# Parameter names of the per-step bodies in the propagation phase (sync, GpSimd, vector and tensor queues)

A Trainium2 kernel in raw Bass, reviewed for correctness before it was run.

## The reference

~~~python
import numpy as np
import jax
import jax.numpy as jnp
def _softmax(x, axis=-1):
    return jax.nn.softmax(x, axis=axis)
def _gelu(x):
    return jax.nn.gelu(x, approximate=True)
def _silu(x):
    return jax.nn.silu(x)
def _sigmoid(x):
    return jax.nn.sigmoid(x)
def _layernorm(x, axis=-1, eps=1e-05):
    m = jnp.mean(x, axis=axis, keepdims=True)
    v = jnp.var(x, axis=axis, keepdims=True)
    return (x - m) / jnp.sqrt(v + eps)
def _scatter_add(tgt, idx, src, axis=0):
    return tgt.at[idx].add(src)
def _segment_sum(src, seg, n):
    return jax.ops.segment_sum(src, seg, n)
kernel_name = 'mk_gnn_resnorm_d2_gnn_r32_db1ccd'
def setup_inputs(seed: int=0):
    np.random.seed(seed)
    _w = jnp.asarray
    def _rec_inputs():
        import jax
        import jax.numpy as jnp
        _gk = jax.random.key(seed)
        x = -0.0005121 + 1.001 * jax.random.normal(jax.random.fold_in(_gk, 1), (50000, 64), jnp.float32)
        src = jax.random.randint(jax.random.fold_in(_gk, 2), (50000,), 0, 50000, jnp.int32)
        dst = jax.random.randint(jax.random.fold_in(_gk, 3), (50000,), 0, 50000, jnp.int32)
        _o = jnp.argsort(dst, stable=True)
        src = src[_o]
        dst = dst[_o]
        edge_attr_32 = -5.3897e-05 + 0.999841 * jax.random.normal(jax.random.fold_in(_gk, 12), (50000, 32), jnp.float32)
        edge_weight = jax.random.uniform(jax.random.fold_in(_gk, 13), (50000,), jnp.float32, 0.0, 0.999999)
        return (x, src, dst, edge_attr_32, edge_weight)
    x, src, dst, edge_attr_32, edge_weight = _rec_inputs()
    def _L0_gnn_setup():
        import jax, jax.numpy as jnp
        import numpy as np
        ALPHA = 0.1
        K = 10
        N_NODES = 50000
        N_EDGES = 25000
        D_FEAT = 64
        key = jax.random.key(seed)
        k1, k2, k3, k4 = jax.random.split(key, 4)
        x = jax.random.normal(k1, (N_NODES, D_FEAT), dtype=jnp.float32)
        edge_src = jax.random.randint(k2, (N_EDGES,), 0, N_NODES, dtype=jnp.int32)
        edge_dst = jax.random.randint(k3, (N_EDGES,), 0, N_NODES, dtype=jnp.int32)
        edge_weight = jax.random.uniform(k4, (N_EDGES,), dtype=jnp.float32)
        return {'x': x, 'edge_src': edge_src, 'edge_dst': edge_dst, 'edge_weight': edge_weight}
    _L0_gnn_all = _L0_gnn_setup()
    _L0_gnn_in = {k: v for k, v in _L0_gnn_all.items() if k in ()}
    del _L0_gnn_all
    def _L1_gnn_setup():
        import jax, jax.numpy as jnp
        import numpy as np
        N_NODES = 50000
        N_EDGES = 25000
        D_NODE = 64
        D_EDGE = 32
        MSG_FEATS = [128, 64]
        NODE_FEATS = [128, 64]
        LN_EPS = 1e-06
        def _he_normal(key, fan_in, fan_out):
            std = np.sqrt(2.0 / fan_in).astype(np.float32)
            return jax.random.normal(key, (fan_in, fan_out), jnp.float32) * std
        def _layernorm(x, g, b):
            m = jnp.mean(x, axis=-1, keepdims=True)
            v = jnp.mean(jnp.square(x - m), axis=-1, keepdims=True)
            return (x - m) * jax.lax.rsqrt(v + LN_EPS) * g + b
        def _mlp(x, layers):
            for W, b, g, beta in layers:
                x = _layernorm(jax.nn.relu(x @ W + b), g, beta)
            return x
        key = jax.random.key(seed)
        ks = jax.random.split(key, 8)
        inp = {}
        inp['nodes'] = jax.random.normal(ks[0], (N_NODES, D_NODE), jnp.float32)
        inp['edges'] = jax.random.normal(ks[1], (N_EDGES, D_EDGE), jnp.float32)
        inp['senders'] = jax.random.randint(ks[2], (N_EDGES,), 0, N_NODES)
        inp['receivers'] = jax.random.randint(ks[3], (N_EDGES,), 0, N_NODES)
        inp['eps'] = jax.random.normal(ks[4], (1,), jnp.float32) * 0.1
        def make_mlp(k, in_dim, feats, prefix):
            kk = jax.random.split(k, len(feats))
            d = in_dim
            for i, (ki, f) in enumerate(zip(kk, feats)):
                inp[f'{prefix}_W{i}'] = _he_normal(ki, d, f)
                inp[f'{prefix}_b{i}'] = jnp.zeros((f,), jnp.float32)
                inp[f'{prefix}_g{i}'] = jnp.ones((f,), jnp.float32)
                inp[f'{prefix}_beta{i}'] = jnp.zeros((f,), jnp.float32)
                d = f
        make_mlp(ks[5], D_NODE, MSG_FEATS, 'self')
        make_mlp(ks[6], D_NODE + D_EDGE, MSG_FEATS, 'msg')
        make_mlp(ks[7], MSG_FEATS[-1], NODE_FEATS, 'node')
        return inp
    _L1_gnn_all = _L1_gnn_setup()
    _L1_gnn_in = {k: v for k, v in _L1_gnn_all.items() if k in ('eps', 'self_W0', 'self_b0', 'self_g0', 'self_beta0', 'self_W1', 'self_b1', 'self_g1', 'self_beta1', 'msg_W0', 'msg_b0', 'msg_g0', 'msg_beta0', 'msg_W1', 'msg_b1', 'msg_g1', 'msg_beta1', 'node_W0', 'node_b0', 'node_g0', 'node_beta0', 'node_W1', 'node_b1', 'node_g1', 'node_beta1')}
    del _L1_gnn_all
    return {'x': x, 'src': src, 'dst': dst, 'edge_attr_32': edge_attr_32, 'edge_weight': edge_weight, 'L1_gnn_eps': _L1_gnn_in['eps'], 'L1_gnn_self_W0': _L1_gnn_in['self_W0'], 'L1_gnn_self_b0': _L1_gnn_in['self_b0'], 'L1_gnn_self_g0': _L1_gnn_in['self_g0'], 'L1_gnn_self_beta0': _L1_gnn_in['self_beta0'], 'L1_gnn_self_W1': _L1_gnn_in['self_W1'], 'L1_gnn_self_b1': _L1_gnn_in['self_b1'], 'L1_gnn_self_g1': _L1_gnn_in['self_g1'], 'L1_gnn_self_beta1': _L1_gnn_in['self_beta1'], 'L1_gnn_msg_W0': _L1_gnn_in['msg_W0'], 'L1_gnn_msg_b0': _L1_gnn_in['msg_b0'], 'L1_gnn_msg_g0': _L1_gnn_in['msg_g0'], 'L1_gnn_msg_beta0': _L1_gnn_in['msg_beta0'], 'L1_gnn_msg_W1': _L1_gnn_in['msg_W1'], 'L1_gnn_msg_b1': _L1_gnn_in['msg_b1'], 'L1_gnn_msg_g1': _L1_gnn_in['msg_g1'], 'L1_gnn_msg_beta1': _L1_gnn_in['msg_beta1'], 'L1_gnn_node_W0': _L1_gnn_in['node_W0'], 'L1_gnn_node_b0': _L1_gnn_in['node_b0'], 'L1_gnn_node_g0': _L1_gnn_in['node_g0'], 'L1_gnn_node_beta0': _L1_gnn_in['node_beta0'], 'L1_gnn_node_W1': _L1_gnn_in['node_W1'], 'L1_gnn_node_b1': _L1_gnn_in['node_b1'], 'L1_gnn_node_g1': _L1_gnn_in['node_g1'], 'L1_gnn_node_beta1': _L1_gnn_in['node_beta1']}
def reference(x, src, dst, edge_attr_32, edge_weight, L1_gnn_eps, L1_gnn_self_W0, L1_gnn_self_b0, L1_gnn_self_g0, L1_gnn_self_beta0, L1_gnn_self_W1, L1_gnn_self_b1, L1_gnn_self_g1, L1_gnn_self_beta1, L1_gnn_msg_W0, L1_gnn_msg_b0, L1_gnn_msg_g0, L1_gnn_msg_beta0, L1_gnn_msg_W1, L1_gnn_msg_b1, L1_gnn_msg_g1, L1_gnn_msg_beta1, L1_gnn_node_W0, L1_gnn_node_b0, L1_gnn_node_g0, L1_gnn_node_beta0, L1_gnn_node_W1, L1_gnn_node_b1, L1_gnn_node_g1, L1_gnn_node_beta1):
    import jax
    import jax.numpy as jnp
    def _L0_gnn_ref(x, edge_src, edge_dst, edge_weight):
        import jax, jax.numpy as jnp
        import numpy as np
        ALPHA = 0.1
        K = 10
        N_NODES = 50000
        N_EDGES = 25000
        D_FEAT = 64
        def step(h, _):
            msgs = h[edge_src] * edge_weight[:, None]
            agg = jax.ops.segment_sum(msgs, edge_dst, num_segments=N_NODES)
            h_new = (1.0 - ALPHA) * agg + ALPHA * x
            return (h_new, None)
        h, _ = jax.lax.scan(step, x, None, length=K)
        return h
    def _L1_gnn_ref(nodes, edges, senders, receivers, eps, self_W0, self_b0, self_g0, self_beta0, self_W1, self_b1, self_g1, self_beta1, msg_W0, msg_b0, msg_g0, msg_beta0, msg_W1, msg_b1, msg_g1, msg_beta1, node_W0, node_b0, node_g0, node_beta0, node_W1, node_b1, node_g1, node_beta1):
        import jax, jax.numpy as jnp
        import numpy as np
        N_NODES = 50000
        N_EDGES = 25000
        D_NODE = 64
        D_EDGE = 32
        MSG_FEATS = [128, 64]
        NODE_FEATS = [128, 64]
        LN_EPS = 1e-06
        def _he_normal(key, fan_in, fan_out):
            std = np.sqrt(2.0 / fan_in).astype(np.float32)
            return jax.random.normal(key, (fan_in, fan_out), jnp.float32) * std
        def _layernorm(x, g, b):
            m = jnp.mean(x, axis=-1, keepdims=True)
            v = jnp.mean(jnp.square(x - m), axis=-1, keepdims=True)
            return (x - m) * jax.lax.rsqrt(v + LN_EPS) * g + b
        def _mlp(x, layers):
            for W, b, g, beta in layers:
                x = _layernorm(jax.nn.relu(x @ W + b), g, beta)
            return x
        s = jnp.concatenate([senders, receivers], axis=0)
        r = jnp.concatenate([receivers, senders], axis=0)
        e = jnp.concatenate([edges, edges], axis=0)
        self_layers = [(self_W0, self_b0, self_g0, self_beta0), (self_W1, self_b1, self_g1, self_beta1)]
        msg_layers = [(msg_W0, msg_b0, msg_g0, msg_beta0), (msg_W1, msg_b1, msg_g1, msg_beta1)]
        node_layers = [(node_W0, node_b0, node_g0, node_beta0), (node_W1, node_b1, node_g1, node_beta1)]
        h_nodes = _mlp(nodes, self_layers)
        msg_in = jnp.concatenate([nodes[s], e], axis=-1)
        messages = _mlp(msg_in, msg_layers)
        aggr = jax.ops.segment_sum(messages, r, num_segments=N_NODES)
        return _mlp(h_nodes + eps * h_nodes + aggr, node_layers)
    x = _layernorm(x + _L0_gnn_ref(x, src, dst, edge_weight), axis=-1)
    x = _layernorm(x + _L1_gnn_ref(x, edge_attr_32, src, dst, L1_gnn_eps, L1_gnn_self_W0, L1_gnn_self_b0, L1_gnn_self_g0, L1_gnn_self_beta0, L1_gnn_self_W1, L1_gnn_self_b1, L1_gnn_self_g1, L1_gnn_self_beta1, L1_gnn_msg_W0, L1_gnn_msg_b0, L1_gnn_msg_g0, L1_gnn_msg_beta0, L1_gnn_msg_W1, L1_gnn_msg_b1, L1_gnn_msg_g1, L1_gnn_msg_beta1, L1_gnn_node_W0, L1_gnn_node_b0, L1_gnn_node_g0, L1_gnn_node_beta0, L1_gnn_node_W1, L1_gnn_node_b1, L1_gnn_node_g1, L1_gnn_node_beta1), axis=-1)
    return x
_drawn_inputs = setup_inputs
def setup_inputs(seed=0):
    import zlib
    import numpy as np
    out = dict(_drawn_inputs(seed))
    spreads = {'L1_gnn_self_b0': (0.0, 0.1),
     'L1_gnn_self_g0': (1.0, 0.2),
     'L1_gnn_self_beta0': (0.0, 0.1),
     'L1_gnn_self_b1': (0.0, 0.1),
     'L1_gnn_self_g1': (1.0, 0.2),
     'L1_gnn_self_beta1': (0.0, 0.1),
     'L1_gnn_msg_b0': (0.0, 0.1),
     'L1_gnn_msg_g0': (1.0, 0.2),
     'L1_gnn_msg_beta0': (0.0, 0.1),
     'L1_gnn_msg_b1': (0.0, 0.1),
     'L1_gnn_msg_g1': (1.0, 0.2),
     'L1_gnn_msg_beta1': (0.0, 0.1),
     'L1_gnn_node_b0': (0.0, 0.1),
     'L1_gnn_node_g0': (1.0, 0.2),
     'L1_gnn_node_beta0': (0.0, 0.1),
     'L1_gnn_node_b1': (0.0, 0.1),
     'L1_gnn_node_g1': (1.0, 0.2),
     'L1_gnn_node_beta1': (0.0, 0.1)}
    factors = {}
    for name, (base, spread) in spreads.items():
        noise = np.random.default_rng([zlib.crc32(name.encode()), seed]).standard_normal(out[name].shape)
        drawn = base * np.exp(spread * noise) if base else spread * noise
        out[name] = jnp.asarray(drawn.astype(out[name].dtype))
    for name, factor in factors.items():
        out[name] = (out[name] * factor).astype(out[name].dtype)
    return out
~~~

## The kernel before

This version passed the check below.

Parts that the change does not touch are left out, as marked.

~~~python
import numpy as np
import concourse.bass as bass
from concourse import mybir
from contextlib import ExitStack
N = 50000
E = 50000
D = 64
DE = 32
H = 128
P = 128
T = 392
NP = P * T
FULL = N // T
REST = N - FULL * T
PAD_ID = NP - 1
U = 28
GROUPS = T // U
PAIRS = GROUPS // 2
ZROW = NP
TRASH = NP
K_STEPS = 10
ALPHA = 0.1
XD = D + 1
BIG = 1 << 22
Q = 4
ROUNDS = T // Q
TAILS = REST // (2 * Q)
assert REST % (2 * Q) == 0
NS = 3
EPS_MLP = 1e-6
EPS_OUT = 1e-5
MLPS = ("msg", "self", "node")
def build_program(nc, A, out):
    fp32, i32 = mybir.dt.float32, mybir.dt.int32
    ALU, ACT, AX = mybir.AluOpType, mybir.ActivationFunctionType, mybir.AxisListType
    OFF = bass.IndirectOffsetOnAxis
    ds = bass.ds
    def dram(name, shape, dt=fp32):
        return nc.dram_tensor(name, shape, dt).ap()
    xa = dram("xa", [NP, XD])
    run_sums = [dram(f"run_sums{i}", [NP + P, D]) for i in range(2)]
    msg_sums = dram("msg_sums", [NP + P, D])
    x1 = dram("x1", [NP, D])
# ... lines 44 to 56 left out
    xa_g, x1_g, self_g, ea_g = grid(xa), grid(x1), grid(h_self), grid(edge_attr)
    run_g = [grid(t[0:NP, :]) for t in run_sums]
    msg_g, agg_g = grid(msg_sums[0:NP, :]), grid(aggr_src[0:NP, :])
    xa_flat = xa.rearrange("n (d o) -> (n d) o", o=1)
    out_g = out[0:FULL * T, :].rearrange("(p t) d -> p t d", t=T)
    ctx = ExitStack()
    with ctx:
        ctx.enter_context(nc.allow_non_contiguous_dma(reason="a column of indices beside the rows, and the partitions' next ids"))
        def sb(name, shape, dt=fp32):
            return ctx.enter_context(nc.sbuf_tensor(name, shape, dt))
        def pb(name, shape, dt=fp32):
            return ctx.enter_context(nc.psum_tensor(name, shape, dt))
        def sem(name):
            return ctx.enter_context(nc.semaphore(name))
# ... lines 71 to 96 left out
        WG_STEPS = 17
# ... lines 98 to 110 left out
        idx_out = [sb(f"idx_out{b}", [P, U], i32) for b in range(2)]
        sums = [sb(f"sums{b}", [P, U, D]) for b in range(2)]
        c_mean = sb("c_mean", [P, U])
        c_sq = sb("c_sq", [P, U])
        c_sd = sb("c_sd", [P, U])
        c_rs = sb("c_rs", [P, U])
        KIN = {"msg": D + DE, "self": D, "node": D}
# ... lines 118 to 166 left out
        (const_pads, const_zeros, const_all, prep, ids_ready, zrow_ready, graph_ready, in_loaded, weights_loaded,
# ... lines 168 to 172 left out
         e_res, f_sum, f_mean, f_cen, f_sq, f_var, f_sd, f_rs, f_out, src_slot_ready, pool_passed, pe_passed, sp_passed) = [sem(n) for n in names]
        (lp_written, idx_loaded, gathered, sums_stored, idx_saved, x_loaded, x1_stored, m_idx, m_rows, m_got,
         m_add_loaded, msum_stored, self_stored, e_idx_loaded, e_loaded, e_x1_loaded, e_gathered, out_stored, tail_stored) = [
            [sem(f"{n}{b}") for b in range(2)] for n in
            ("lp_written idx_loaded gathered sums_stored idx_saved x_loaded x1_stored m_idx m_rows m_got "
             "m_add_loaded msum_stored self_stored e_idx_loaded e_loaded e_x1_loaded e_gathered out_stored tail_stored").split()]
        block = ctx.enter_context(nc.Block())
        def per_step(eng, body):
            with eng.Fori(0, (K_STEPS - 2) // 2) as pair:
                body(2 * pair + 1, 0, 1)
                body(2 * pair + 2, 1, 0)
            body(K_STEPS - 1, 0, 1)
        LAST = 1
        C_OPS = 7
# ... lines 187 to 197 left out
        def _(sp):
# ... lines 199 to 202 left out
            sp.dma_start(dst_t[0:FULL - 1, T:T + 1],
                         A["dst"][T:FULL * T].rearrange("(p t) -> p t", t=T)[:, 0:1]).then_inc(in_loaded, 16)
            sp.dma_start(dst_t[FULL - 1:FULL, T:T + 1],
                         A["dst"][FULL * T:FULL * T + 1].rearrange("(p t) -> p t", p=1)).then_inc(in_loaded, 16)
            sp.wait_ge(zrow_ready, 1)
            sp.dma_start(xa_g[:, :, D:XD].bitcast(i32), node_row_t[:, :].unsqueeze(2)).then_inc(xa_ready, 16)
            sp.dma_start(xa[0:N, 0:D], A["x"][:, :]).then_inc(xa_ready, 16)
            sp.wait_ge(const_zeros, 1)
            sp.dma_start(xa[N:N + P, 0:D], zeros[:, 0:D]).then_inc(xa_ready, 16)
            sp.dma_start(xa[N + P:NP, 0:D], zeros[0:NP - N - P, 0:D]).then_inc(xa_ready, 16)
            for t in (*run_sums, msg_sums, aggr_src):
                sp.dma_start(t[NP:NP + P, :], zeros[:, 0:D]).then_inc(copied, 16)
            sp.wait_ge(ids_ready, 1)
            sp.dma_start(line(src_ids), src_t[:, :]).then_inc(ids_written, 16)
            sp.dma_start(line(dst_ids), dst_t[:, 0:T]).then_inc(ids_written, 16)
            sp.dma_start(line(src_vals), src_f[:, :]).then_inc(ids_written, 16)
            sp.wait_ge(ids_written, 48)
            for b in range(2):
                sp.dma_start(idx[b][:, :], line(src_ids)[:, b * U:(b + 1) * U]).then_inc(idx_loaded[b], 16)
            sp.dma_start(edge_attr[0:E, :].rearrange("(a b) d -> a (b d)", b=25),
                         A["edge_attr_32"].rearrange("(a b) d -> a (b d)", b=25)).then_inc(copied, 16)
            sp.dma_start(edge_attr[N:N + P, :], zeros[:, 0:DE]).then_inc(copied, 16)
            sp.dma_start(edge_attr[N + P:NP, :], zeros[0:NP - N - P, 0:DE]).then_inc(copied, 16)
            for g in range(GROUPS):
                sp.dma_start(agg_g[:, g * U:(g + 1) * U, :],
                             zeros[:, :].rearrange("p (u d) -> p u d", d=D)).then_inc(copied, 16)
            for b in range(2):
                sp.wait_ge(lp_written[b], 16 * U * PAIRS)
            sp.dma_start(node_row_t[:, :].unsqueeze(2), xa_g[:, :, D:XD].bitcast(i32)).then_inc(nodes_loaded, 16)
            sp.wait_ge(nodes_loaded, 16)
            sp.dma_start(line(node_rows), node_row_t[:, :]).then_inc(node_rows_written, 16)
            sp.wait_ge(before_kept, GROUPS + 1)
            sp.dma_start(line(add_rows), add_row_t[:, :]).then_inc(add_rows_written, 16)
            def fill_idx(s, i, b, source):
                sp.wait_ge(gathered[b], 16 * U * (PAIRS * s + i))
                sp.dma_start(idx[b][:, :], line(source)[:, ds((2 * i + b) * U, U)]).then_inc(idx_loaded[b], 16)
            def pass0_out(i, b):
                sp.wait_ge(scanned, U * (2 * i + b + 1))
                sp.dma_start(run_g[0][:, ds((2 * i + b) * U, U), :], sums[b][:, :, :]).then_inc(sums_stored[b], 16)
                sp.wait_ge(scaled0, 3 * (2 * i + b) + 1)
                sp.sem_inc(sp_passed, 1)
                sp.dma_start(line(in_rows)[:, ds((2 * i + b) * U, U)], idx_out[b][:, :]).then_inc(idx_saved[b], 16)
            with sp.Fori(1, PAIRS) as i:
                for b in range(2):
                    fill_idx(0, i, b, src_ids)
                    pass0_out(i - 1, b)
            for b in range(2):
                pass0_out(PAIRS - 1, b)
            for b in range(2):
                sp.wait_ge(idx_saved[b], 16 * PAIRS)
            def one_step(s, read, write):
                for b in range(2):
                    sp.wait_ge(gathered[b], 16 * U * PAIRS * s)
                    sp.dma_start(idx[b][:, :], line(in_rows)[:, b * U:(b + 1) * U]).then_inc(idx_loaded[b], 16)
                def store(i, b):
                    sp.wait_ge(scanned, T * s + U * (2 * i + b + 1))
                    sp.dma_start(run_g[write][:, ds((2 * i + b) * U, U), :], sums[b][:, :, :]).then_inc(sums_stored[b], 16)
                with sp.Fori(1, PAIRS) as i:
                    for b in range(2):
                        fill_idx(s, i, b, in_rows)
                        store(i - 1, b)
                for b in range(2):
                    store(PAIRS - 1, b)
            per_step(sp, one_step)
            sp.wait_ge(node_rows_written, 16)
            def load_x(i, b):
                sp.dma_start(xrow[b], xa_g[:, ds((2 * i + b) * U, U), 0:D]).then_inc(x_loaded[b], 16)
            def store_x1(i, b):
                sp.wait_ge(c_step, C_OPS * (2 * i + b + 1))
                sp.dma_start(x1_g[:, ds((2 * i + b) * U, U), :], sums[b][:, :, :]).then_inc(x1_stored[b], 16)
            for b in range(2):
                sp.wait_ge(gathered[b], 16 * U * PAIRS * K_STEPS)
                sp.dma_start(idx[b][:, :], line(node_rows)[:, b * U:(b + 1) * U]).then_inc(idx_loaded[b], 16)
                load_x(0, b)
            with sp.Fori(1, PAIRS) as i:
                for b in range(2):
                    fill_idx(K_STEPS, i, b, node_rows)
                    store_x1(i - 1, b)
                    load_x(i, b)
            for b in range(2):
                store_x1(PAIRS - 1, b)
            for b in range(2):
                sp.wait_ge(x1_stored[b], 16 * PAIRS)
            sp.wait_ge(ids_written, 48)
            sp.wait_ge(add_rows_written, 16)
            sp.wait_ge(copied, 16 * (4 + 3 + GROUPS))
            def msg_round(i, b, r):
                first = isinstance(r, int)
                if not first:
                    sp.wait_ge(m_got[b], 16 * 2 * Q * i)
                sp.dma_start(m_src[b][:, :], line(src_ids)[:, ds(r * Q, Q)]).then_inc(m_idx[b], 16)
                sp.dma_start(m_dst[b][:, :], line(dst_ids)[:, ds(r * Q, Q)]).then_inc(m_idx[b], 16)
                if not first:
                    sp.wait_ge(t_done, NS * (r - 1))
                    sp.wait_ge(eq_ready, r - 1)
                for t in range(2):
                    sp.dma_start(x_in[b][t][:, :, D:D + DE], ea_g[:, ds(r * Q, Q), :]).then_inc(m_rows[b], 16)
                sp.dma_start(x_in[b][2], x1_g[:, ds(r * Q, Q), :]).then_inc(m_rows[b], 16)
                sp.dma_start(m_val[b][:, :], line(src_vals)[:, ds(r * Q, Q)]).then_inc(m_rows[b], 16)
                if not (isinstance(r, int) and r == 0):
                    msg_out(r - 1, 1 - b, first)
            def msg_out(r, b, first):
                if not first:
                    sp.wait_ge(adds_done, 16 * Q * (r - 1))
                sp.dma_start(m_add[b][:, :], line(add_rows)[:, ds(r * Q, Q)]).then_inc(m_add_loaded[b], 16)
                sp.wait_ge(scanned, T * K_STEPS + Q * (r + 1))
                sp.dma_start(msg_g[:, ds(r * Q, Q), :], msum[b]).then_inc(msum_stored[b], 16)
# ... lines 310 to 359 left out
        def _(pool):
# ... lines 361 to 369 left out
            nc.gpsimd.memset(ones[:, :], 1.0).then_inc(const_all, 1)
            nc.gpsimd.memset(mean_h[:, :], 1.0 / H).then_inc(const_all, 1)
            nc.gpsimd.memset(eps_mlp[:, :], EPS_MLP).then_inc(const_all, 1)
            nc.gpsimd.memset(eps_out[:, :], EPS_OUT).then_inc(const_all, 1)
            nc.gpsimd.memset(sums[1][:, :, :], 0.0).then_inc(const_all, 1)
            pool.wait_ge(const_all, 9)
            nc.gpsimd.affine_select(out=ident[:, :], in_=ident[:, :], compare_op=ALU.not_equal, fill=1.0,
                                    base=0, pattern=[[-1, P]], channel_multiplier=1).then_inc(const_all, 1)
            nc.gpsimd.affine_select(out=upper[:, :], in_=ones[:, :], compare_op=ALU.is_gt, fill=0.0,
                                    base=0, pattern=[[1, P]], channel_multiplier=-1).then_inc(const_all, 1)
            nc.gpsimd.affine_select(out=lower[:, :], in_=ones[:, :], compare_op=ALU.is_gt, fill=0.0,
                                    base=0, pattern=[[-1, P]], channel_multiplier=1).then_inc(const_all, 1)
            def passed():
                pool.sem_inc(pool_passed, 1)
            pool.wait_ge(xa_ready, 16 * 4)
            with pool.Fori(0, PAIRS) as i:
                for b in range(2):
                    pool.wait_ge(lp_slots_ready, 2 * (2 * i + b + 1))
                    passed()
                    for t in range(U):
                        pool.indirect_dma_start(xa_flat, OFF(ap=lp_slot[b][:, t:t + 1], axis=0), row_slot[b][:, t:t + 1].bitcast(fp32),
                                                None, bounds_check=NP * XD - 1, oob_is_err=False).then_inc(lp_written[b], 16)
            for b in range(2):
                pool.wait_ge(lp_written[b], 16 * U * PAIRS)
            def gather_group(table, width, s, i, b):
                pool.wait_ge(idx_loaded[b], 16 * (PAIRS * s + i + 1))
                passed()
                for t in range(U):
                    pool.indirect_dma_start(got[b][:, t, 0:width], None, table,
                                            OFF(ap=idx[b][:, t:t + 1], axis=0)).then_inc(gathered[b], 16)
            def end_of_pass(s, table):
                for b in range(2):
                    pool.wait_ge(sums_stored[b], 16 * PAIRS * (s + 1))
                pool.wait_ge(carry_ready, s + 1)
                passed()
                pool.indirect_dma_start(table, OFF(ap=fix_row[:, 0:1], axis=0), carry[:, :], None,
                                        compute_op=ALU.add).then_inc(carry_added, 16)
                pool.wait_ge(carry_added, 16 * (s + 1))
                passed()
            def one_pass(table, width, s):
                for b in range(2):
                    gather_group(table, width, s, 0, b)
                with pool.Fori(1, PAIRS) as i:
                    for b in range(2):
                        pool.wait_ge(scanned, T * s + U * (2 * i + b - 1))
                        gather_group(table, width, s, i, b)
            one_pass(xa[:, :], XD, 0)
            pool.wait_ge(graph_ready, 1)
            pool.wait_ge(copied, 16 * (4 + 3 + GROUPS))
            end_of_pass(0, run_sums[0][:, :])
            def one_step(s, read, write):
                one_pass(run_sums[read][:, :], D, s)
                end_of_pass(s, run_sums[write][:, :])
            per_step(pool, one_step)
            for b in range(2):
                gather_group(run_sums[LAST][:, :], D, K_STEPS, 0, b)
            with pool.Fori(1, PAIRS) as i:
                for b in range(2):
                    pool.wait_ge(c_step, C_OPS * (2 * i + b - 2) + 1)
                    gather_group(run_sums[LAST][:, :], D, K_STEPS, i, b)
            for b in range(2):
                pool.wait_ge(x1_stored[b], 16 * PAIRS)
            passed()
            def add_column(r, b, n, t):
                pool.wait_ge(dsum_ready, r + 1)
                pool.wait_ge(m_add_loaded[b], n)
                if not (isinstance(r, int) and r == 0 and t == 0):
                    pool.wait_ge(adds_done, 16 * (Q * r + t))
                passed()
                pool.indirect_dma_start(aggr_src[:, :], OFF(ap=m_add[b][:, t:t + 1], axis=0), dsum[b][:, t, :],
                                        None, compute_op=ALU.add).then_inc(adds_done, 16)
            def msg_round(i, b, r):
                first = isinstance(r, int)
                pool.wait_ge(m_idx[b], 32 * (i + 1))
                if not first:
                    pool.wait_ge(t_done, NS * (r - 1))
                passed()
                for t in range(Q):
                    pool.indirect_dma_start(x_in[b][0][:, t, 0:D], None, x1[:, :],
                                            OFF(ap=m_src[b][:, t:t + 1], axis=0)).then_inc(m_got[b], 16)
                    pool.indirect_dma_start(x_in[b][1][:, t, 0:D], None, x1[:, :],
                                            OFF(ap=m_dst[b][:, t:t + 1], axis=0)).then_inc(m_got[b], 16)
                    if not first:
                        add_column(r - 2, b, 16 * i, t)
            by_pair(pool, msg_round)
            for r in (ROUNDS - 2, ROUNDS - 1):
                for t in range(Q):
                    add_column(r, r % 2, 16 * ROUNDS // 2, t)
            for b in range(2):
                pool.wait_ge(msum_stored[b], 16 * ROUNDS // 2)
            pool.wait_ge(carry_ready, K_STEPS + 1)
            pool.indirect_dma_start(msg_sums[:, :], OFF(ap=fix_row[:, 0:1], axis=0), carry[:, :], None,
                                    compute_op=ALU.add).then_inc(carry_added, 16)
            pool.wait_ge(carry_added, 16 * (K_STEPS + 1))
            def node_gathers(i, s):
                pool.wait_ge(e_idx_loaded[s], 16 * (i + 1))
                passed()
                for t in range(Q):
                    pool.indirect_dma_start(e_got[s][:, t, :], None, msg_sums[:, :],
                                            OFF(ap=e_idx[s][:, t:t + 1], axis=0)).then_inc(e_gathered[s], 16)
            for s in range(2):
                node_gathers(0, s)
            with pool.Fori(1, ROUNDS // 2) as i:
# ... lines 473 to 476 left out
        def _(act):
# ... lines 478 to 489 left out
            with act.Fori(0, PAIRS) as i:
                for b in range(2):
# ... lines 492 to 494 left out
                    act.wait_ge(c_step, C_OPS * g + 4)
                    nc.scalar.activation(xrow[b], sums[b][:, :, :], ACT.Square).then_inc(c_act, 1)
                    act.wait_ge(c_step, C_OPS * g + 5)
                    nc.scalar.activation(c_sd[:, :], c_sq[:, :], ACT.Sqrt, bias=eps_out[:, 0:1], scale=1.0 / D).then_inc(c_act, 1)
            def mlp(n, S, first, names, between, last):
                for s, m in enumerate(names):
# ... lines 501 to 503 left out
                    K = KIN[m]
# ... lines 505 to 536 left out
            def msg_round(i, b, r):
                first = isinstance(r, int) and r == 0
                def between():
                    if not first:
                        msg_sum(r - 1, 1 - b)
                mlp(lambda s: NS * r + s + 1, NS, first, ("msg", "msg", "self"), between, lambda: None)
            by_pair(act, msg_round)
            msg_sum(ROUNDS - 1, 1)
            with act.Fori(0, ROUNDS // 2) as i:
                def final_norm():
# ... lines 547 to 549 left out
                    for s in range(2):
                        act.wait_ge(f_var, 2 * i + s + 1)
                        nc.scalar.activation(sd2[s], v2[s], ACT.Sqrt, bias=eps_out[:, 0:1], scale=1.0 / D).then_inc(f_sd, 1)
                mlp(lambda s: NS * ROUNDS + 2 * i + s + 1, 2, False, ("node", "node"), lambda: None, final_norm)
        @block.vector
        def _(dve):
            V = nc.vector
# ... lines 557 to 609 left out
                        ins = V.scalar_tensor_tensor(bank[:, t * P:(t + 1) * P], bank[:, t * P:(t + 1) * P],
                                                     src_slot[b][:, k:k + 1], lower[:, :], ALU.is_equal, ALU.mult,
                                                     accum_out=before[:, k:k + 1])
                    ins.then_inc(before_done, 1)
                dve.wait_ge(before_done, U // Q * (g + 1))
                V.tensor_scalar(before_all[:, ds(g * U, U)], before[:, :], 1.0, None, ALU.min).then_inc(before_kept, 1)
            for b in range(2):
                count_before(0, b)
            with dve.Fori(1, PAIRS) as i:
                for b in range(2):
                    dve.wait_ge(lp_written[b], 16 * U * i)
                    lp_slots(i, b)
                    count_before(i, b)
            dve.wait_ge(before_kept, GROUPS)
            link(V.tensor_scalar(scratch[:, :], src_f[:, :], trash_f[:, 0:1], None, ALU.subtract))
            link(V.tensor_tensor(scratch[:, :], scratch[:, :], before_all[:, :], ALU.mult))
            V.tensor_tensor(add_row_t[:, :], src_f[:, :], scratch[:, :], ALU.subtract).then_inc(before_kept, 1)
            def scan_group(s, i, b):
                g = 2 * i + b
                if not (isinstance(i, int) and i == 0 and isinstance(s, int) and s == 0):
                    dve.wait_ge(sums_stored[b], 16 * (PAIRS * s + i))
                for t in range(U):
                    at = T * s + U * g + t
                    if not (isinstance(at, int) and at == 0):
                        dve.wait_ge(scanned, at)
                    prev = sums[b][:, t - 1, :] if t else sums[1 - b][:, U - 1, :]
                    V.scalar_tensor_tensor(sums[b][:, t, :], prev, same[:, ds(g * U + t, 1)], got[b][:, t, 0:D],
                                           ALU.mult, ALU.add).then_inc(scanned, 1)
            def pass0_group(i, b):
                g = 2 * i + b
                dve.wait_ge(gathered[b], 16 * U * (i + 1))
                if not (isinstance(i, int) and i == 0):
                    dve.wait_ge(idx_saved[b], 16 * i)
                V.tensor_copy(idx_out[b][:, :], got[b][:, :, D:XD].rearrange("p u o -> p (u o)").bitcast(i32)).then_inc(scaled0, 1)
                V.tensor_tensor(got[b][:, :, 0:D], got[b][:, :, 0:D], bc(weight[:, ds(g * U, U)], D), ALU.mult).then_inc(scaled0, 1)
                dve.wait_ge(scaled0, 3 * g + 2)
                V.tensor_scalar(xw[:, ds(g * U, U), :], got[b][:, :, 0:D], ALPHA, None, ALU.mult).then_inc(scaled0, 1)
                scan_group(0, i, b)
            def carries(s):
                dve.wait_ge(carry_ps, s + 1)
                if not (isinstance(s, int) and s == 0):
                    dve.wait_ge(carry_added, 16 * s)
                V.tensor_copy(carry[:, :], ps[0][:, 0:D]).then_inc(carry_ready, 1)
            for b in range(2):
                pass0_group(0, b)
            with dve.Fori(1, PAIRS) as i:
                for b in range(2):
                    pass0_group(i, b)
            carries(0)
            dve.wait_ge(scaled0, 3 * GROUPS)
            def one_step(s, read, write):
                with dve.Fori(0, PAIRS) as i:
                    for b in range(2):
                        g = 2 * i + b
                        done = 2 * GROUPS * (s - 1) + 2 * g
                        dve.wait_ge(gathered[b], 16 * U * (PAIRS * s + i + 1))
                        V.tensor_tensor(got[b][:, :, 0:D], got[b][:, :, 0:D], bc(weight9[:, ds(g * U, U)], D), ALU.mult).then_inc(scaled, 1)
                        dve.wait_ge(scaled, done + 1)
                        V.tensor_tensor(got[b][:, :, 0:D], got[b][:, :, 0:D], xw[:, ds(g * U, U), :], ALU.add).then_inc(scaled, 1)
                        dve.wait_ge(scaled, done + 2)
                        scan_group(s, i, b)
                carries(s)
            per_step(dve, one_step)
            def first_norm(i, b):
                    at = C_OPS * (2 * i + b)
                    dve.wait_ge(gathered[b], 16 * U * (PAIRS * K_STEPS + i + 1))
                    dve.wait_ge(c_act, 3 * (2 * i + b) + 1)
                    dve.wait_ge(sums_stored[b], 16 * PAIRS * K_STEPS)
                    if not (isinstance(i, int) and i == 0):
                        dve.wait_ge(x1_stored[b], 16 * i)
                    V.scalar_tensor_tensor(sums[b][:, :, :], got[b][:, :, 0:D], 1.0 - ALPHA, xrow[b], ALU.mult, ALU.add).then_inc(c_step, 1)
                    dve.wait_ge(c_step, at + 1)
                    V.tensor_reduce(c_mean[:, :], sums[b][:, :, :], AX.X, ALU.add).then_inc(c_step, 1)
                    dve.wait_ge(c_step, at + 2)
                    V.tensor_scalar(c_mean[:, :], c_mean[:, :], 1.0 / D, None, ALU.mult).then_inc(c_step, 1)
                    dve.wait_ge(c_step, at + 3)
                    V.tensor_tensor(sums[b][:, :, :], sums[b][:, :, :], bc(c_mean[:, :], D), ALU.subtract).then_inc(c_step, 1)
                    dve.wait_ge(c_act, 3 * (2 * i + b) + 2)
                    V.tensor_reduce(c_sq[:, :], xrow[b], AX.X, ALU.add).then_inc(c_step, 1)
                    dve.wait_ge(c_act, 3 * (2 * i + b) + 3)
                    V.reciprocal(c_rs[:, :], c_sd[:, :]).then_inc(c_step, 1)
                    dve.wait_ge(c_step, at + 6)
                    V.tensor_tensor(sums[b][:, :, :], sums[b][:, :, :], bc(c_rs[:, :], D), ALU.mult).then_inc(c_step, 1)
            for b in range(2):
                first_norm(0, b)
            with dve.Fori(1, PAIRS) as i:
                for b in range(2):
                    first_norm(i, b)
            def mlp(n, S, first, names, outs, free):
                for s, m in enumerate(names):
                    dve.wait_ge(sd_ready, n(s))
                    V.reciprocal(rs1[s], sd1[s]).then_inc(rs_ready, 1)
                for s, m in enumerate(names):
                    dve.wait_ge(rs_ready, n(s))
                    if not first:
                        dve.wait_ge(gained, n(s) - S)
                    q = ps_b[s][:, 0:Q * D].rearrange("p (q d) -> p q d", d=D)
                    V.tensor_tensor(u[s], q, bc(rs1[s], D), ALU.mult).then_inc(scaled_u, 1)
                for s, m in enumerate(names):
                    dve.wait_ge(scaled_u, n(s))
                    V.tensor_tensor(u[s], u[s], rows(c0[m][:, :], Q), ALU.add).then_inc(u_ready, 1)
# ... lines 711 to 737 left out
            def msg_round(i, b, r):
# ... lines 739 to 746 left out
                def free(s):
                    if s == 0 and not first:
                        dve.wait_ge(scanned, T * K_STEPS + Q * r)
                    if s == 2 and not new:
                        dve.wait_ge(self_stored[b], 16 * i)
                mlp(lambda s: NS * r + s + 1, NS, first, ("msg", "msg", "self"), (msg_dst, msg[b], hself[b]), free)
                if not new:
                    dve.wait_ge(msum_stored[b], 16 * i)
# ... lines 755 to 761 left out
            by_pair(dve, msg_round)
            carries(K_STEPS)
            def node_round(i, tails):
                n = lambda s: 2 * i + s + 1
                for s in range(2):
                    dve.wait_ge(e_loaded[s], 32 * (i + 1))
                    V.tensor_tensor(e_self[s], e_self[s], e_agg[s], ALU.add).then_inc(e_added, 1)
                for s in range(2):
# ... lines 770 to 772 left out
                    V.tensor_tensor(e_x[s], e_self[s], e_got[s], ALU.add).then_inc(e_ready, 1)
                mlp(lambda s: NS * ROUNDS + 2 * i + s + 1, 2, False, ("node", "node"), e_y, lambda s: None)
                for s in range(2):
                    dve.wait_ge(out_ready, NS * ROUNDS + n(s))
# ... lines 777 to 797 left out
                        dve.wait_ge(tail_stored[s], 16 * tails)
                    V.tensor_tensor(e_out[s], e_y[s], bc(rs2[s], D), ALU.mult).then_inc(f_out, 1)
            node_round(0, None)
            with dve.Fori(1, TAILS + 1) as i:
                node_round(i, i)
            with dve.Fori(TAILS + 1, ROUNDS // 2) as i:
                node_round(i, TAILS)
        @block.tensor
        def _(pe):
            M = nc.tensor.matmul
            pe.wait_ge(const_all, 12)
            pe.wait_ge(ids_ready, 1)
            M(ps[0][:, 0:P], dst_f[:, 0:1].to_broadcast([P, P]), ident[:, :], start=True, stop=True).then_inc(weights_mm, 1)
            pe.wait_ge(weights_loaded, 16 * 25)
            for k, m in enumerate(MLPS):
                at = ps[1][:, k * D:(k + 1) * D]
                M(at, cols[m][:, 2:3].to_broadcast([P, P]), w1[m][:, :], start=True, stop=False)
                ins = M(at, ones[0:1, :], b1[m][:, :], start=False, stop=True)
            ins.then_inc(weights_mm, 1)
            pe.wait_ge(prep, WG_STEPS)
            for k, m in enumerate(MLPS):
                ins = M(ps[2][:, k * D:(k + 1) * D], center[:, :], wc[m][:, :], start=True, stop=True)
            ins.then_inc(weights_mm, 1)
            def src_rows(i, b):
                g = 2 * i + b
                pe.wait_ge(src_slot_ready, g + 1)
                for c in range(U // Q):
                    bank = ps[6 + (b + c) % 2]
                    if not (isinstance(i, int) and b == 0 and c < 2):
                        pe.wait_ge(before_done, U // Q * g + c - 1)
                    for t in range(Q):
                        k = c * Q + t
                        ins = M(bank[:, t * P:(t + 1) * P], src_slot[b][:, k:k + 1].to_broadcast([P, P]), ident[:, :], start=True, stop=True)
                    ins.then_inc(eq_before_ps, 1)
            for b in range(2):
                src_rows(0, b)
            with pe.Fori(1, PAIRS) as i:
                for b in range(2):
                    src_rows(i, b)
            def carries(s, tail):
                if tail is None:
                    pe.wait_ge(scanned, T * (s + 1))
                    tail = sums[1][:, U - 1, :]
                else:
                    pe.wait_ge(scanned, T * K_STEPS + T)
                if not (isinstance(s, int) and s == 0):
                    pe.wait_ge(carry_ready, s)
                M(ps[0][:, 0:D], carry_sel[:, :], tail, start=True, stop=True).then_inc(carry_ps, 1)
            pe.wait_ge(graph_ready, 1)
            carries(0, None)
            per_step(pe, lambda s, read, write: carries(s, None))
            pe.wait_ge(weights_ready, 1)
            pe.wait_ge(carry_ready, K_STEPS)
            pe.wait_ge(before_done, U // Q * GROUPS)
            def mlp(n, S, first, names, xs, ready, between):
                for s, m in enumerate(names):
                    ready(s)
                    if not first:
                        pe.wait_ge(sq_ready, n(s) - S)
                    pe.sem_inc(pe_passed, 1)
                    K = KIN[m]
                    for t in range(Q):
                        ins = nc.tensor.transpose(ps_a[s][0:K, t * P:(t + 1) * P], xs[s][:, t, :], ident[:, :])
                    ins.then_inc(t_done, 1)
                for s, m in enumerate(names):
                    pe.wait_ge(xt_ready, n(s))
                    if not first:
                        pe.wait_ge(scaled_u, n(s) - S)
                    M(ps_b[s][:, :], w0[m][:, :], xt[s][0:KIN[m], :], start=True, stop=True).then_inc(h_done, 1)
                between()
                for s, m in enumerate(names):
                    pe.wait_ge(ht_ready, n(s))
                    M(ps_a[s][:, :], center[:, :], ht[s], start=True, stop=True).then_inc(c_done, 1)
                for s, m in enumerate(names):
                    pe.wait_ge(sq_ready, n(s))
                    for t in range(Q):
                        M(ps_b[s][:, t * D:(t + 1) * D], ht[s][:, t * P:(t + 1) * P], wc[m][:, :], start=True, stop=True)
                    for t in range(Q):
                        ins = M(ps_b[s][:, Q * D + t:Q * D + t + 1], sq[s][:, t * P:(t + 1) * P], mean_h[:, :], start=True, stop=True)
                    ins.then_inc(q_done, 1)
            def column_sums(r, b):
                pe.wait_ge(out_ready, NS * r + 2)
                pe.wait_ge(eq_ready, r + 1)
                if not (isinstance(r, int) and r == 0):
                    pe.wait_ge(dsum_ready, r)
                for t in range(Q):
                    ins = M(ps_sum[:, t * D:(t + 1) * D], eq[b][:, t, :], msg[b][:, t, :], start=True, stop=True)
                ins.then_inc(dsum_ps, 1)
            def msg_round(i, b, r):
                first = isinstance(r, int) and r == 0
                def ready(s):
                    if s == 0:
                        pe.wait_ge(m_got[b], 16 * 2 * Q * (i + 1))
                        pe.wait_ge(m_rows[b], 64 * (i + 1))
                def between():
                    if not first:
                        pe.wait_ge(eq_ready, r)
                    for t in range(Q):
                        ins = M(ps_eq[:, t * P:(t + 1) * P], m_val[b][:, t:t + 1].to_broadcast([P, P]), ident[:, :], start=True, stop=True)
                    ins.then_inc(eq_ps, 1)
                    if not first:
                        column_sums(r - 1, 1 - b)
                mlp(lambda s: NS * r + s + 1, NS, first, ("msg", "msg", "self"), x_in[b], ready, between)
            by_pair(pe, msg_round)
            column_sums(ROUNDS - 1, 1)
            carries(K_STEPS, msum[1][:, Q - 1, :])
            pe.wait_ge(carry_ready, K_STEPS + 1)
            with pe.Fori(0, ROUNDS // 2) as i:
                mlp(lambda s: NS * ROUNDS + 2 * i + s + 1, 2, False, ("node", "node"), e_x,
                    lambda s: pe.wait_ge(e_ready, 2 * i + s + 1), lambda: None)
def kernel(**inputs):
    from concourse import bacc
# ... lines 910 to 912 left out
    for name, value in inputs.items():
        a = np.ascontiguousarray(value)
        arrays[f"in_{name}"] = a
        aps[name] = nc.dram_tensor(f"in_{name}", a.shape, mybir.dt.from_np(a.dtype), kind="ExternalInput").ap()
    out = nc.dram_tensor("out_x", (N, D), mybir.dt.float32, kind="ExternalOutput").ap()
# ... lines 918 to 921 left out
~~~

## The change

The propagation phase runs nine steps after pass 0, alternating between the two DRAM tables in `run_sums`. Each of the sync, GpSimd, vector and tensor queues gives `per_step` a body that takes the step number, the index of the table gathered from and the index of the table written. The change gives those two indices the names `source` and `target` on all four queues shown. The schedule, the semaphores and the instructions are meant to stay as they are.

~~~diff
--- before.py
+++ after.py
@@ -249,15 +249,15 @@
             for b in range(2):
                 pass0_out(PAIRS - 1, b)
             for b in range(2):
                 sp.wait_ge(idx_saved[b], 16 * PAIRS)
-            def one_step(s, read, write):
+            def one_step(s, source, target):
                 for b in range(2):
                     sp.wait_ge(gathered[b], 16 * U * PAIRS * s)
                     sp.dma_start(idx[b][:, :], line(in_rows)[:, b * U:(b + 1) * U]).then_inc(idx_loaded[b], 16)
                 def store(i, b):
                     sp.wait_ge(scanned, T * s + U * (2 * i + b + 1))
-                    sp.dma_start(run_g[write][:, ds((2 * i + b) * U, U), :], sums[b][:, :, :]).then_inc(sums_stored[b], 16)
+                    sp.dma_start(run_g[target][:, ds((2 * i + b) * U, U), :], sums[b][:, :, :]).then_inc(sums_stored[b], 16)
                 with sp.Fori(1, PAIRS) as i:
                     for b in range(2):
                         fill_idx(s, i, b, in_rows)
                         store(i - 1, b)
@@ -416,11 +416,11 @@
             one_pass(xa[:, :], XD, 0)
             pool.wait_ge(graph_ready, 1)
             pool.wait_ge(copied, 16 * (4 + 3 + GROUPS))
             end_of_pass(0, run_sums[0][:, :])
-            def one_step(s, read, write):
-                one_pass(run_sums[read][:, :], D, s)
-                end_of_pass(s, run_sums[write][:, :])
+            def one_step(s, source, target):
+                one_pass(run_sums[source][:, :], D, s)
+                end_of_pass(s, run_sums[target][:, :])
             per_step(pool, one_step)
             for b in range(2):
                 gather_group(run_sums[LAST][:, :], D, K_STEPS, 0, b)
             with pool.Fori(1, PAIRS) as i:
@@ -656,9 +656,9 @@
                 for b in range(2):
                     pass0_group(i, b)
             carries(0)
             dve.wait_ge(scaled0, 3 * GROUPS)
-            def one_step(s, read, write):
+            def one_step(s, source, target):
                 with dve.Fori(0, PAIRS) as i:
                     for b in range(2):
                         g = 2 * i + b
                         done = 2 * GROUPS * (s - 1) + 2 * g
@@ -844,9 +844,9 @@
                     pe.wait_ge(carry_ready, s)
                 M(ps[0][:, 0:D], carry_sel[:, :], tail, start=True, stop=True).then_inc(carry_ps, 1)
             pe.wait_ge(graph_ready, 1)
             carries(0, None)
-            per_step(pe, lambda s, read, write: carries(s, None))
+            per_step(pe, lambda s, source, target: carries(s, None))
             pe.wait_ge(weights_ready, 1)
             pe.wait_ge(carry_ready, K_STEPS)
             pe.wait_ge(before_done, U // Q * GROUPS)
             def mlp(n, S, first, names, xs, ready, between):
~~~

## The check

The check is the build for the chip, then a run in the instruction-level simulator with its race detector on. The run must end, and the outputs must be finite and agree with the reference within bounds. The ways it can end:

A. it passes
B. a data race: two accesses to the same memory (SBUF, PSUM or DRAM) that nothing orders, a PSUM bank conflict among them
C. a semaphore race: a wait that different increments can meet, or an increment or clear that is not ordered with a wait and can change what the wait sees
D. deadlock or hang: instructions wait on each other for ever, whether the build finds the cycle, the simulator stops, or the run times out
E. NaN or inf turns up in an output or on the way
F. wrong values: finite, but they differ from the reference by more than the check allows
G. a read of memory that was never written or still holds another tile's data, or an access out of bounds
H. the build refuses the kernel: no space, an operand or instruction that the hardware rules do not allow, or a check of the builder such as low-precision accumulation
I. the chip stops the program with an error

## The review, before the run

**What the edit reaches.** `per_step` calls its body by position: `body(2 * pair + 1, 0, 1)`, `body(2 * pair + 2, 1, 0)`, `body(K_STEPS - 1, 0, 1)`. No keyword argument can break. Position two was `read` and is now `source`; position three was `write` and is now `target`, in the same order on all four queues.

**Leftover names.** The sync body used `write` once, in `store`, which is now `run_g[target]`. The GpSimd body used `read` and `write` once each, and both are replaced. The vector body and the tensor lambda use neither. All four bodies are shown in full, so no stale name can raise a NameError.

**Shadowing, the place that deserves the least trust.** `fill_idx(s, i, b, source)` already has a parameter called `source`. It is a separate function, and inside `one_step` it is called as `fill_idx(s, i, b, in_rows)`, so it still loads from `in_rows` and not from the integer 0 or 1. `store` closes over `target` and is called within the same `one_step` call, so it sees that step's value. Neither name is rebound in a body.

**Table alternation.** Pass 0 stores to `run_g[0]`. Step 1 gathers from table 0 and stores to 1, step 2 goes from 1 to 0, and so on. `Fori(0, 4)` covers steps 1 to 8, and step 9 goes from 0 to 1. `LAST = 1` matches. Sync and GpSimd agree on the target, so `end_of_pass` adds the carry to the table just stored.

**Order on the tables.**
- Next-step gathers follow `sums_stored[b] >= 16 * PAIRS * (s + 1)` and `carry_added >= 16 * (s + 1)` on the GpSimd queue. Stores and carry add have therefore landed.
- A store into a table that the previous step gathered waits for `scanned` at `T * s + U * (2 * i + b + 1)`. That scan needs gathers of step s, which are issued only after the previous pass was wholly scanned.

**Counts, with T=392, U=28, GROUPS=14, PAIRS=7.**
- `idx_loaded[b]`: seven loads per pass, one before the loop and six inside it. The gather of group (s, i) waits for 16·(7s+i+1), which matches.
- `gathered[b]`: 16·28 per group. The first refill of step s waits for 16·196·s, the total of all earlier passes.
- `sums_stored[b]`: one store per group. The scan of (s, i) waits for 16·(7s+i), so the earlier store of the same buffer has finished reading.
- `scanned`: 392 per pass, 3920 after ten passes, the `T * K_STEPS` base used later.
- `scaled`: 28 per step. `done` starts at 28(s−1)+2g, and the waits on `done + 1` and `done + 2` meet exactly.
- `carry_ps`, `carry_ready` and `carry_added`: one increment per pass. The tensor lambda still calls `carries(s, None)`, which waits for 392(s+1) scans and `carry_ready >= s`.

**Buffers in flight.** `idx[b]` is refilled only after its gathers complete. `got[b]` is gathered again only after `scanned >= T * s + U * (2 * i + b - 1)`, the end of the group two back. At a pass boundary `end_of_pass` closes this.

**PSUM, shapes, dtypes, numerics.** No bank, access pattern, allocation or arithmetic operation changes. The carry matmul still writes `ps[0][:, 0:D]` with `start=True, stop=True`, and its reuse waits for `carry_ready`.

**Uninitialised or out-of-bounds reads.** The zero rows at `NP` and the index tables are prepared by unchanged code. The table indices remain 0 and 1 in a list of two.

**Build.** The traced instruction stream should be identical to that of the version that passed. Parameter names enter no instruction, tensor name or semaphore name in the lines shown. Any body in the elided ACT lines would also be called by position and is unaffected.

Chances: A 97%, B 0.5%, C 0.5%, D 0.5%, E 0.2%, F 0.5%, G 0.2%, H 0.5%, I 0.1%.

Forecast: A

## The result

The version passed the check.

## Which parts matter

Each of these was run through the same check:

- the change without its part at lines 420 to 422 (from `def one_step(s, read, write):`) of the kernel before: passed the check

## Why

The change renames two positional parameters in four functions and changes nothing else. It holds for the reasons below, taken in order of risk.

**Argument order.** `per_step` calls `body(2 * pair + 1, 0, 1)`, `body(2 * pair + 2, 1, 0)` and `body(K_STEPS - 1, 0, 1)`. A body sees positions, not names. The second position was `read` and is `source`; the third was `write` and is `target`. Had the GpSimd body alone been declared `(s, target, source)`, step 1 would have gathered from `run_sums[1]`, whose node rows no earlier pass in the lines shown stores, while the sync queue stored into it (not run).

**Uses inside the bodies.** Sync had one use, now `run_g[target]`. GpSimd had two, now `run_sums[source]` and `run_sums[target]`. The vector body and the tensor lambda have none. A forgotten `write` would have been looked up outside the function; in the lines shown no such name exists there, so tracing would have stopped with a name error (not run).

**The shared name `source`.** `fill_idx(s, i, b, source)` already had a parameter of that name. The step body calls it as `fill_idx(s, i, b, in_rows)`, so its local `source` is the index table, while the body's `source` is 0 or 1. Passing the body's `source` there would have handed an integer to `line` (not run).

**Agreement of the queues.** Sync stores to the table that GpSimd names in `end_of_pass(s, run_sums[target][:, :])`. Steps alternate 0 to 1 and 1 to 0. `Fori(0, 4)` covers steps 1 to 8, and step 9 writes table 1, as `LAST = 1` expects.

**Order between steps.** The next gathers stand behind `pool.wait_ge(sums_stored[b], 16 * PAIRS * (s + 1))` and `pool.wait_ge(carry_added, 16 * (s + 1))` on the same queue. A store into the table gathered one step earlier waits for `scanned` of the current step. That scan needs gathers which start only after the previous pass ended. Neither the waits nor the counts changed.

**The partial run.** With the GpSimd part left out, that body kept `read, write` while the others had `source, target`, and the check passed. This supports the positional argument: the queues need the same order of values, not the same names.

**What is not settled.** No run left out any of the other three parts. No comparison of the two built programs is shown, so that the instruction streams are identical is read from the code. The ACT lines left out are covered by the pass of the whole program, not by reading.

## On a chip

The edit adds nothing for the chip to decide, going by the code. An older point stays open: the Trainium skill's DMA page (Bandwidth & Descriptors) says that an accumulating scatter with a repeated index in one DMA keeps only one addend, and the lines that fill `fix_row`, `src_slot` and `trash_f` are left out. The last write of `add_row_t` is shown: where `before_all` is 1 the id is replaced by the value in `trash_f`. For `fix_row` it is not shown whether repeats fall only on a trash row. Nothing shown says whether the simulator models that loss.

## The review in hindsight

The forecast was right. The deciding step was to note that `per_step` passes its arguments by position, and then to list every use of the old names: one on sync, two on GpSimd, none on the vector and tensor queues. The review also settled the one real suspicion, the second `source` in `fill_idx`, by quoting the call with `in_rows`. The partial run agrees with the reading by position, since a body with the old names works beside bodies with the new ones. The semaphore counts were not needed for this edit, but they are right: seven `idx_loaded` increments of 16 per buffer and pass, 28 `scaled` increments per step, 392 `scanned` per pass.

## What to carry to other kernels

When parameters are renamed, find how the function is called: a call by position depends on the order of the parameters, a call by keyword on their names. Then list every use in each body, and check that the new name does not collide with one already used nearby. Where several engines' bodies share one driver, check that they agree on which position is the table read and which the table written; here a run with one body still under the old names passed.
